# A change to a kernel

A Trainium2 kernel in raw Bass. Each change is traced through the code before it is run; then its result is given, and at the end why.

## The inputs

From the reference program:

~~~python
kernel_name = 'mk_seq_preln_d4_jaxref_r8_9c3d10'
~~~

The reference program's inputs, by name, type and shape:

~~~text
L0_attn_x: float32 [8, 256, 256]
L0_attn_wq: float32 [256, 256]
L0_attn_wk: float32 [256, 256]
L0_attn_wv: float32 [256, 256]
L0_attn_wo: float32 [256, 256]
L0_attn_bo: float32 [256]
L0_ffn_w_gate: float32 [256, 64]
L0_ffn_w_shared_up: float32 [256, 128]
L0_ffn_w_shared_down: float32 [64, 256]
L0_ffn_w_up: float32 [64, 256, 64]
L0_ffn_w_down: float32 [64, 32, 256]
L1_attn_wq: float32 [256, 256]
L1_attn_wk: float32 [256, 256]
L1_attn_wv: float32 [256, 256]
L1_attn_wo: float32 [256, 256]
L1_attn_rel_pos: float32 [127, 8]
L1_ffn_in_gamma: float32 [256]
L1_ffn_in_beta: float32 [256]
L1_ffn_agg_w: float32 [256, 256]
L1_ffn_agg_b: float32 [256]
L1_ffn_pn_gamma: float32 [256]
L1_ffn_pn_beta: float32 [256]
L1_ffn_d1_w: float32 [256, 1024]
L1_ffn_d1_b: float32 [1024]
L1_ffn_d2_w: float32 [1024, 256]
L1_ffn_d2_b: float32 [256]
L1_ffn_bc_w: float32 [256, 256]
L1_ffn_bc_b: float32 [256]
L1_ffn_gate_w: float32 [256, 256]
L1_ffn_gate_b: float32 [256]
L1_ffn_out_gamma: float32 [256]
L1_ffn_out_beta: float32 [256]
L2_attn_wq: float32 [256, 2048]
L2_attn_bq: float32 [2048]
L2_attn_wkv: float32 [256, 1024]
L2_attn_bkv: float32 [1024]
L2_attn_wo: float32 [2048, 256]
L2_ffn_Wsh_up: float32 [2, 256, 128]
L2_ffn_Wsh_down: float32 [2, 128, 256]
L2_ffn_Wrt_up: float32 [16, 256, 128]
L2_ffn_Wrt_down: float32 [16, 128, 256]
L2_ffn_W_router: float32 [256, 16]
L3_attn_Wq: float32 [3072, 256]
L3_attn_Wk: float32 [3072, 256]
L3_attn_Wv: float32 [2048, 256]
L3_attn_Wo: float32 [256, 2048]
L3_ffn_gate_w: float32 [256, 32]
L3_ffn_w_gate: float32 [32, 256, 176]
L3_ffn_w_up: float32 [32, 256, 176]
L3_ffn_w_down: float32 [32, 176, 256]
L3_ffn_sw_gate: float32 [256, 352]
L3_ffn_sw_up: float32 [256, 352]
L3_ffn_sw_down: float32 [352, 256]
~~~

## The kernel

This version passes the check below. Parts that the changes do not touch are left out, as marked.

~~~python
import math
from contextlib import ExitStack
import numpy as np
import concourse.bass as bass
from concourse import mybir
F32 = mybir.dt.float32
F32R = mybir.dt.float32r
BF16 = mybir.dt.bfloat16
I32 = mybir.dt.int32
ALU = mybir.AluOpType
ACT = mybir.ActivationFunctionType
AX = mybir.AxisListType
P = 128
B, S, C = 8, 256, 256
TILES = B * S // P
KT = C // P
QT = S // P
BIG = 3.0e38
MASKED = -1.0e30
BLANK = 336
PAIRS = B // 2
def need(eng, sem, value):
    if isinstance(value, int) and value <= 0:
        return
    eng.wait_ge(sem, value)
class Stage:
    def __init__(self, core):
        self.nc, self.core, self.stack, self.sems = core.nc, core, ExitStack(), []
# ... lines 29 to 36 left out
    def sb(self, name, shape, dtype=F32):
        return self.stack.enter_context(self.nc.sbuf_tensor(self.core.unique(name), shape, dtype))
    def sem(self, name):
        s = self.nc.alloc_semaphore(self.core.unique(name))
        self.sems.append(s)
        return s
class Core:
    def __init__(self, nc, stack):
        self.nc, self.count = nc, 0
        def sb(name, shape, dtype=F32):
            return stack.enter_context(nc.sbuf_tensor(name, shape, dtype))
        self.x = sb("x_sb", [P, TILES, C])
        self.rstd = sb("rstd", [P, TILES])
        self.shift = sb("shift", [P, TILES])
        self.ident = sb("ident_sb", [P, P])
        self.blank = sb("blank", [P, BLANK])
        self.ident_bf = sb("ident_bf", [P, P], BF16)
        self.split = ExitStack()
        self.norm_t_high, self.norm_t_low = (self.split.enter_context(nc.sbuf_tensor(name, [P, KT, TILES * P], F32R))
                                             for name in ("norm_t_high", "norm_t_low"))
        self.bank = [stack.enter_context(nc.psum_tensor(f"bank{i}", [P, 512], F32)) for i in range(8)]
# ... lines 58 to 60 left out
def load_stage(core, x_in, ident_in):
    nc = core.nc
    with Stage(core) as st:
        loaded, zeroed = st.sem("loaded"), st.sem("zeroed")
        with nc.Block() as block:
            @block.gpsimd
# ... lines 67 to 73 stand in the diff
                sp.dma_start(core.ident[:], ident_in).then_inc(loaded, 16)
# ... lines 75 to 88 left out
def norm_stage(core, early_loads=(), depth=4, eps=1e-5, whole=None, normed=None):
    nc, x = core.nc, core.x
    DEPTH, PART, BY_DVE = depth, 2 * QT, B // 2
    with Stage(core) as st:
# ... lines 93 to 101 left out
        bank = core.bank
        def columns(t, b):
            return t[:, :, b * S:(b + 1) * S]
        with nc.Block() as block:
# ... lines 106 to 110 left out
            def _(pool):
                nc.gpsimd.memset(minus_half[:], -0.5).then_inc(pool_step, 1)
                for n in range(TILES // PART):
                    part = slice(n * PART, (n + 1) * PART)
                    pool.wait_ge(meanvar_ready, (n + 1) * PART)
# ... lines 116 to 203 left out
        self.HG, self.G, self.rope, self.causal, self.scale = heads, groups, rope, causal, scale
# ... lines 205 to 208 left out
        at, self.segment, self.parts = 0, {}, []
        for name, width, s in zip(names, widths, scales):
# ... lines 211 to 213 left out
        self.wo_at, self.width = at, at + heads * C
# ... lines 215 to 224 left out
        self.sums = [i for i, p in enumerate(self.pieces) if p[1]]
def wide_attention_stage(core, cfg, w_in, consts_in):
    nc, x, bank = core.nc, core.x, core.bank
# ... lines 228 to 231 left out
    p_bank, s_bank, t_bank, o_bank, y_bank = bank[0:2], bank[2:4], bank[4], bank[5], bank[6:8]
# ... lines 233 to 247 left out
            zeroed = st.sem("zeroed")
# ... lines 249 to 253 left out
            bias = st.sb("bias", [P, G, HG + 1])
# ... lines 255 to 265 left out
        sums = [st.sb("sums", [P, QT]) for _ in range(2)]
        inv = [st.sb("inv", [P, QT]) for _ in range(2)]
# ... lines 268 to 698 left out
        self.scale = -1 / math.sqrt(self.D)
# ... lines 700 to 708 left out
def narrow_attention_stage(core, cfg, w_in, wo_in, rows_in, table_in, bias_in=None, blanks=None):
    nc, x, bank = core.nc, core.x, core.bank
# ... lines 711 to 713 left out
    W = KT * C
# ... lines 715 to 728 left out
        sums = [st.sb("sums", [P, QT, H]) for _ in range(2)]
        probs = [[st.sb("probs", [P, QT, S]) for _ in range(4)] for _ in range(2)]
        probs_t = [[st.sb("probs_t", [P, NB]) for _ in range(4)] for _ in range(2)]
        inv = st.sb("inv", [P, QT, H])
# ... lines 733 to 741 left out
        zeroed, bias_added = st.sem("zeroed"), st.sem("bias_added")
# ... lines 743 to 1033 left out
    def __init__(self, experts, top, groups, gated, act, router, capacity=None):
        self.E, self.top, self.NG, self.gated, self.act = experts, top, groups, gated, act
        self.router, self.capacity = router, capacity
        self.up = (2 if gated else 1) * KT * P
# ... lines 1038 to 1040 left out
        self.width = self.pick_at + P
def route_stage(core, cfg, w_in, gates_t, consts_in, early_loads):
    nc, bank, E = core.nc, core.bank, cfg.E
    FILL = 8 - cfg.top
    CHUNK = 512
# ... lines 1046 to 1051 left out
        logits_t = [st.sb("logits_t", [E, CHUNK]) for _ in range(2)]
        logits = st.sb("logits", [P, TILES, E])
        scored = st.sb("scored", [P, TILES, E])
# ... lines 1055 to 1058 left out
        total, inv, tile_max = (st.sb(n, [P, TILES]) for n in ("total", "inv", "tile_max"))
        gates = st.sb("gates", [P, TILES, P])
        w_loaded, w_high, w_low = st.sem("w_loaded"), st.sem("w_high"), st.sem("w_low")
        t_done, t_copied = st.sem("t_done"), st.sem("t_copied")
        logits_done, logits_ready = st.sem("logits_done"), st.sem("logits_ready")
        scored_ready, chain, gates_ready = st.sem("scored_ready"), st.sem("chain"), st.sem("gates_ready")
        g_done, g_high, g_low = st.sem("g_done"), st.sem("g_high"), st.sem("g_low")
        shifted_ready = st.sem("shifted_ready")
        if cfg.capacity:
            before = st.sb("before", [P, P])
# ... lines 1069 to 1137 left out
                def after(ins):
                    steps[0] += 1
                    ins.then_inc(chain, 1)
                    dve.wait_ge(chain, steps[0])
                def spread(t, n):
                    return t.rearrange("p (t a) -> p t a", a=1).to_broadcast([P, TILES, n])
# ... lines 1144 to 1219 left out
def experts_stage(core, cfg, w_in, gates_t, staged, w_loaded):
    nc, x, bank, NG = core.nc, core.x, core.bank, cfg.NG
    HALF, STEP = TILES * P // 2, 512
    a_bank, up_bank, pick_bank, y_bank = bank[0:2], bank[2], bank[3], bank[4:8]
    with Stage(core) as st:
# ... lines 1225 to 1260 left out
        with nc.Block() as block:
# ... lines 1262 to 1325 left out
            def _(act):
# ... lines 1327 to 1331 left out
                def work(g):
                    for s in range(2):
# ... lines 1334 to 1339 left out
                        nc.scalar.activation(hidden_parts[s][0][:], hidden[s][:], ACT.Copy).then_inc(hidden_high, 1)
# ... lines 1341 to 1344 left out
            def _(dve):
# ... lines 1346 to 1352 left out
                def add_to_x(c):
                    dve.wait_ge(y_done, c + 1)
                    for i, y in enumerate(y_bank):
                        tile = c * TILES // 2 + 2 * i
                        tiles = x[:, tile:tile + 2, :]
                        ins = nc.vector.tensor_tensor(tiles, y[:].rearrange("p (t c) -> p t c", t=2), tiles, ALU.add)
                    ins.then_inc(y_read, 1)
                def work(g):
                    for s in range(2):
# ... lines 1362 to 1366 left out
                        if cfg.gated:
                            dve.wait_ge(up_done, r + 1)
                            nc.vector.tensor_tensor(hidden[s][:], acted[s][:], up_bank[:], ALU.mult).then_inc(gated_ready, 1)
# ... lines 1370 to 1372 left out
                        nc.vector.tensor_tensor(hidden[s][:], source[:], pick_bank[:], ALU.mult).then_inc(hidden_ready, 1)
# ... lines 1374 to 1383 left out
class SparseExperts:
    def __init__(self, experts, top, hidden, gated, act, router, tiles, shared, sums, crowded):
# ... lines 1386 to 1400 stand in the diff
    cfg = scratch.cfg
# ... lines 1402 to 1410 stand in the diff
    def take(self, rows, shape, dtype=F32):
        n = math.prod(shape)
        floats = n if dtype != BF16 else -(-n // 2)
        part = self.tensor[0:rows, self.at:self.at + floats]
        self.at += floats
        if dtype != F32:
            part = part.bitcast(dtype)[:, 0:n]
# ... lines 1418 to 1438 stand in the diff
            self.tile = self.e >= 0
# ... lines 1440 to 1447 left out
    def steps_of(enter, up, turn, leave):
        for first, end in ((0, SHARED), (SHARED, N)):
            for n in range(first, end + 3):
# ... lines 1451 to 1458 stand in the diff
        weights = st.sb("weights", [P, E * W])
        shared = st.sb("shared", [P, max(shared_width, OUT_RING * C)])
        tile_rows = [norm_t[:, i * ROW:(i + 1) * ROW] for i in range(RING)]
        product = [shared[:, i * C:(i + 1) * C] for i in range(OUT_RING)]
        if cfg.crowded:
            rows_at = E * W - TILES * ROW
# ... lines 1465 to 1477 stand in the diff
        chosen = early.take(P, [TILES, E])
        best, slot_best = early.take(P, [TILES, 8]), early.take(P, [TILES, 8])
        total, inv, tile_max = (early.take(P, [TILES]) for _ in range(3))
        earlier = early.take(P, [P])
        earlier_bf, ones_bf = early.take(P, [P], BF16), early.take(P, [P], BF16)
# ... lines 1483 to 1501 stand in the diff
        gate = st.sb("gate", [P, RING])
        x_t = [st.sb("x_t", [P, KT, P]) for _ in range(2)]
        acted = [st.sb("acted", [P, LH]) for _ in range(2)]
# ... lines 1505 to 1511 stand in the diff
        row_normed, rows_ready = st.sem("row_normed"), st.sem("rows_ready")
        dispatched = [st.sem("dispatched") for _ in range(PORTIONS)]
        row_loaded = [st.sem("row_loaded") for _ in range(RING)]
        x_t_done, x_t_copied, gate_ready = st.sem("x_t_done"), st.sem("x_t_copied"), st.sem("gate_ready")
# ... lines 1516 to 1524 stand in the diff
        first_weights = (weights[:, 0:early_weights], weights_in[:, 0:early_weights]) if cfg.crowded else (weights[:], weights_in)
        norm_stage(core, [(router_w[:], router_in, router_loaded)] + [(t[:], source, tables_loaded) for t, source in zip(tables, tables_in)]
                   + [(shared[:, 0:shared_width], shared_in, shared_loaded), (*first_weights, weights_loaded)], whole=norm_kt, normed=normed)
        with nc.Block() as block:
            @block.sync
            def _(sp):
                if cfg.crowded:
                    sp.wait_ge(rows_ready, 1)
# ... lines 1533 to 1562 stand in the diff
                nc.tensor.matmul(count_bank[0:E, 0:P], before_bf[1][:, TILES, :], ones_bf, start=True, stop=True).then_inc(counts_done, 1)
                pe.wait_ge(tiles_ready, 1)
# ... lines 1565 to 1577 stand in the diff
                    for kt in range(KT):
                        ins = nc.tensor.transpose(x_bank[i.e % 2][:, kt * P:(kt + 1) * P], tile_rows[i.e % RING][:, kt * P:(kt + 1) * P],
# ... lines 1580 to 1613 left out
                pe.wait_ge(zeroed, 1)
# ... lines 1615 to 1625 stand in the diff
                    nc.scalar.activation(acted[i.n % 2][:, 0:i.hidden], up_bank[i.n % 2][:, 0:i.hidden], cfg.act)\
                        .then_inc(acted_ready if cfg.gated else hidden_ready, 1)
                def scaled(i):
# ... lines 1629 to 1639 stand in the diff
            def _(dve):
                count = [0]
                def after(ins):
                    count[0] += 1
                    ins.then_inc(chain, 1)
                    dve.wait_ge(chain, count[0])
                def spread(t, n):
                    return t.rearrange("p (t a) -> p t a", a=1).to_broadcast([P, TILES, n])
# ... lines 1648 to 1659 left out
                ins.then_inc(zeroed, 1)
                nc.vector.memset(ones_bf, 1.0)
# ... lines 1662 to 1668 stand in the diff
                    after(nc.vector.memset(group_values[:, :, GROUPS_OF:8], -BIG))
                dve.wait_ge(tables_loaded, 16 * len(tables))
# ... lines 1671 to 1682 stand in the diff
                    choose(group_values, group_replaced, group_chosen, GROUPS_OF, 2)
                    after(nc.vector.tensor_scalar(group_chosen, group_chosen, -MASKED, MASKED, ALU.mult, ALU.add))
# ... lines 1685 to 1702 left out
                dve.wait_ge(scored_ready, 1)
# ... lines 1704 to 1706 left out
                else:
                    after(nc.vector.tensor_tensor(scored, chosen, scored, ALU.mult))
# ... lines 1709 to 1737 stand in the diff
                    nc.vector.scalar_tensor_tensor(picked[:], row[:, SLOTS_AT:SLOTS_AT + E], own_slot[:, i.e:i.e + 1],
                                                   row[:, GATES_AT:GATES_AT + E], ALU.is_equal, ALU.mult,
                                                   accum_out=gate[:, i.e % RING:i.e % RING + 1]).then_inc(gate_ready, 1)
                def gated(i):
                    dve.wait_ge(acted_ready, i.n + 1)
                    need(dve, h_done, i.n - 1)
                    nc.vector.tensor_tensor(hidden[i.n % 2][:, 0:i.hidden], acted[i.n % 2][:, 0:i.hidden],
                                            up_bank[i.n % 2][:, i.hidden:2 * i.hidden], ALU.mult).then_inc(hidden_ready, 1)
# ... lines 1746 to 1750 left out
                def add_shared(i):
# ... lines 1752 to 1781 stand in the diff
    AGG, BC, D1, D2 = 0, KT * C, 2 * KT * C, 2 * KT * C + KT * hidden
    with Stage(core) as st:
# ... lines 1784 to 1786 left out
        rows = st.sb("rows", [B, 6, C])
        columns = st.sb("columns", [P, HB + 2 * KT])
        wide_rows = st.sb("wide_rows", [P, 2, C])
        gate = st.sb("gate", [P, KT, TILES * P])
        last, current, thought, thought_bias = (st.sb(n, [B, C]) for n in ("last", "current", "thought", "thought_bias"))
# ... lines 1792 to 1800 left out
        var_eps, rstd, shift = (st.sb(n, [P, TILES]) for n in ("var_eps", "rstd", "shift"))
        loaded, last_loaded = st.sem("loaded"), st.sem("last_loaded")
        gate_high, gate_low, gate_done, gate_ready = st.sem("gate_high"), st.sem("gate_low"), st.sem("gate_done"), st.sem("gate_ready")
# ... lines 1804 to 1816 left out
        with nc.Block() as block:
# ... lines 1818 to 1940 left out
            def _(dve):
                count = [0]
                def after(ins):
                    count[0] += 1
                    ins.then_inc(chain, 1)
                    dve.wait_ge(chain, count[0])
# ... lines 1947 to 1970 left out
                for n in range(steps):
# ... lines 1972 to 1975 left out
                    nc.vector.tensor_tensor(act_in[:], wide_bank[:, 0:HB * B].rearrange("p (h b) -> p h b", h=HB),
                                            columns[:, 0:HB].rearrange("p (h a) -> p h a", a=1).to_broadcast([P, HB, B]),
                                            ALU.add).then_inc(act_in_ready, 1)
# ... lines 1979 to 1982 left out
                dve.wait_ge(product_done, 2 + 2 * steps)
                nc.vector.tensor_tensor(message_t[:], wide_bank[:, 0:KT * B].rearrange("p (k b) -> p k b", k=KT),
                                        columns[:, HB + KT:HB + 2 * KT].rearrange("p (k a) -> p k a", a=1).to_broadcast([P, KT, B]),
                                        ALU.add).then_inc(message_ready, 1)
# ... lines 1987 to 1999 left out
                def make_shift(b):
                    dve.wait_ge(rstd_ready, b + 1)
                    nc.vector.scalar_tensor_tensor(tiles(shift, b), tiles(meanvar, b)[:, :, 0], -1.0, tiles(rstd, b),
                                                   ALU.mult, ALU.mult).then_inc(shift_ready, 1)
                def finish(b):
# ... lines 2005 to 2009 left out
                    nc.vector.tensor_tensor(tiles(x, b), tiles(x, b), tiles(z, b), ALU.add).then_inc(x_written, 1)
# ... lines 2011 to 2017 left out
def four_layers_kernel(nc, d, out):
    narrow = (NarrowAttention(16, causal=True), NarrowAttention(32, causal=False))
# ... lines 2020 to 2034 stand in the diff
            with Stage(core) as held:
# ... lines 2036 to 2061 left out
    later = np.where(n[None] > n[:, None], np.float32(-MASKED), np.float32(0))
    return np.concatenate([np.zeros((P, P), np.float32), later, np.zeros((P, P), np.float32)], axis=1)
# ... lines 2064 to 2072 left out
    inv = 1.0 / np.float32(10000.0) ** (np.arange(0, 64, 2, dtype=np.float32) / np.float32(64))
# ... lines 2074 to 2076 left out
    scale = np.float32(1 / 8)
# ... lines 2078 to 2095 left out
        blocks.append(np.concatenate(parts, axis=1))
    return np.stack(blocks)
def hidden_groups(ups, down, owner):
    rows = down.shape[0]
    whole = -(-rows // P) * P
# ... lines 2101 to 2104 left out
    for at in range(0, whole, P):
# ... lines 2106 to 2115 left out
    up, down, shared_up, shared_down = get(0, "w_up", "w_down", "w_shared_up", "w_shared_down")
# ... lines 2117 to 2119 left out
def expert_columns(ups, down):
    rows = down.shape[0]
    down = np.concatenate([down, np.zeros((-rows % P, C), down.dtype)])
    return np.concatenate([by_contraction(np.concatenate(ups, axis=1)), by_contraction(down)], axis=1)
def sparse_weights(i):
    up, down, shared_up, shared_down = (i[f"L2_ffn_{n}"] for n in ("Wrt_up", "Wrt_down", "Wsh_up", "Wsh_down"))
    gate_3, up_3, down_3 = (i[f"L3_ffn_{n}"] for n in ("w_gate", "w_up", "w_down"))
    shared_gate_3, shared_up_3, shared_down_3 = (i[f"L3_ffn_{n}"] for n in ("sw_gate", "sw_up", "sw_down"))
    parts = [slice(at, at + 176) for at in (0, 176)]
    return {"experts_2": np.concatenate([expert_columns([up[e]], down[e]) for e in range(16)], axis=1),
# ... lines 2130 to 2142 stand in the diff
    def by_tile(w):
        return w.reshape(KT, P, -1).transpose(1, 0, 2)
    n = np.arange(P)
    bias_2, value_bias_2 = wide_biases_2(i)
    return {
# ... lines 2148 to 2154 left out
        "place_1": head_rows(32)[0], "spread_1": head_rows(32)[1],
# ... lines 2156 to 2164 stand in the diff
        "thought_columns": np.concatenate([thought(w).reshape(-1, P) for w in ("d1_b", "gate_b", "bc_b")]).T,
# ... lines 2166 to 2177 left out
~~~

## The check

Each version is built for the chip and then run in the instruction-level simulator with its race detector on. The run must end, and the outputs must be finite and agree with the reference within bounds. A version can fail by a data race, a semaphore race, a deadlock, NaN or inf, wrong values, a read of memory that it has not written, or a refusal by the build. The simulator fills memory that was never written with NaN and refuses most reads of bytes that still belong to an earlier tile. The race detector takes semaphore waits and drains, with what follows from them, as order. Queue order serves between TensorE's matmuls and transposes, except in the row-tile case below; on another engine it does not order a compute instruction's write after an earlier compute instruction's read, whatever the distance. It also counts as data races, when nothing orders them, two engines on one PSUM bank and 32-partition quadrant, reads included; two matmuls from different row tiles of one tiling mode into one bank and quadrant; and two Pool instructions in which different Q7 cores both read or both write the same 16 partitions, the cores being counted from each operand's start partition. A wait on an engine's compute instruction covers its earlier compute instructions. Most reads of SBUF or PSUM bytes last written under another tensor's name are refused, padding included.

## Change 1, to the kernel above

~~~diff
--- before.py
+++ after.py
@@ -67,7 +67,8 @@
             def _(pool):
                 nc.gpsimd.memset(core.blank[:], 0.0).then_inc(zeroed, 1)
                 pool.wait_ge(zeroed, 1)
-                nc.gpsimd.iota(core.blank[:, C:C + 1].bitcast(I32), [[0, 1]], base=TILES * P, channel_multiplier=1)
+                for at, rows in ((C, 2), (BLANK - 1, 1)):
+                    nc.gpsimd.iota(core.blank[:, at:at + 1].bitcast(I32), [[0, 1]], base=rows * TILES * P, channel_multiplier=1)
             @block.sync
             def _(sp):
                 sp.dma_start(core.x[:], x_in).then_inc(loaded, 16)
@@ -1386,15 +1387,21 @@
         self.E, self.top, self.H, self.gated, self.act = experts, top, hidden, gated, act
         self.router, self.tiles, self.shared, self.sums, self.crowded = router, tiles, shared, sums, crowded
         self.width = self.part_width(hidden)
-        self.row = -(-(C + 1 + 2 * experts) // 16) * 16
+        self.copies = 1 if sums else top
+        self.used = C + 1 + 2 * experts if sums else C + 2
+        self.row = -(-(self.used + (1 if sums else 0)) // 16) * 16
+        self.id_at = self.row - 1 if sums else C
+        assert not sums or self.row == BLANK
     def part_width(self, hidden):
         return KT * hidden * (2 if self.gated else 1) + -(-hidden // P) * C
-SUM_ROWS = TILES * P + P
 class Scratch:
     def __init__(self, core, name, cfg):
         self.cfg = cfg
         self.rows = core.nc.dram_tensor(f"rows_{name}", (cfg.tiles * P, cfg.row), F32).ap()
-        self.sums = [core.nc.dram_tensor(f"sums_{name}_{r}", (SUM_ROWS, C), F32).ap() for r in range(cfg.sums)]
+        if cfg.sums:
+            self.results = [core.nc.dram_tensor(f"sums_{name}_{r}", (TILES * P + P, C), F32).ap() for r in range(cfg.sums)]
+        else:
+            self.results = [core.nc.dram_tensor(f"products_{name}", (cfg.top * TILES * P + P, C), F32).ap()]
         self.blank = core.nc.alloc_semaphore(f"blank_{name}")
         self.WRITES = 1 + cfg.sums
 def write_blanks(core, sp, scratch):
@@ -1402,9 +1409,10 @@
     sp.dma_start(scratch.rows.rearrange("(i p) r -> p i r", p=P),
                  core.blank[:, 0:cfg.row].rearrange("p (a r) -> p a r", a=1).to_broadcast([P, cfg.tiles, cfg.row]))\
         .then_inc(scratch.blank, 16)
-    for s in scratch.sums:
-        sp.dma_start(s.rearrange("(i p) c -> p i c", p=P),
-                     core.blank[:, 0:C].rearrange("p (a c) -> p a c", a=1).to_broadcast([P, SUM_ROWS // P, C])).then_inc(scratch.blank, 16)
+    if cfg.sums:
+        for s in scratch.results:
+            sp.dma_start(s.rearrange("(i p) c -> p i c", p=P),
+                         core.blank[:, 0:C].rearrange("p (a c) -> p a c", a=1).to_broadcast([P, TILES + 1, C])).then_inc(scratch.blank, 16)
 class Arena:
     def __init__(self, tensor, at):
         self.tensor, self.at = tensor, at
@@ -1418,21 +1426,26 @@
         if len(shape) == 2:
             part = part.rearrange("p (a b) -> p a b", a=shape[0])
         return part
+QUARTERS = 4
+QUARTER = P // QUARTERS
 def sparse_stage(core, cfg, router_in, weights_in, shared_in, tables_in, scratch):
     nc, x, bank, E, H, TOP = core.nc, core.x, core.bank, cfg.E, cfg.H, cfg.top
-    NT, ROW, W, SUMS = cfg.tiles, cfg.row, cfg.width, cfg.sums
+    NT, ROW, W, SUMS, COPIES = cfg.tiles, cfg.row, cfg.width, cfg.sums, cfg.copies
+    MOST = TILES
     FILL = 8 - TOP
     GROUPS_OF = 4 if cfg.router == "limited" else 0
-    SLOTS_AT, GATES_AT = C + 1, C + 1 + E
+    SLOTS_AT, GATES_AT, ID_AT, GATE_AT = C + 1, C + 1 + E, cfg.id_at, C + 1
     RING, OUT_RING = 12, 8
+    LANES = SUMS or OUT_RING
     PORTIONS = 4
-    PT = TILES // PORTIONS
     x_bank, up_bank, h_bank, y_bank = bank[0:2], bank[2:4], bank[4:6], bank[6:8]
-    logits, count_bank, place_bank = bank[0][:, 0:TILES * E].rearrange("p (t e) -> p t e", t=TILES), bank[0], bank[1][:, 0:TILES * E]
+    logits_bank, back_bank, place_bank, count_bank, number_bank = bank[0], bank[1], bank[2][:, 0:TILES * E], bank[3], bank[0]
     LH = max(H, max(cfg.shared))
     KL = -(-LH // P)
     shared_at = [sum(cfg.part_width(h) for h in cfg.shared[:i]) for i in range(len(cfg.shared))]
     shared_width = sum(cfg.part_width(h) for h in cfg.shared)
+    sends = [(t, k) for k in range(TOP) for t in range(TILES)] if COPIES > 1 else [(t, k) for t in range(TILES) for k in range(TOP)]
+    PART = len(sends) // PORTIONS
     class Item:
         def __init__(self, n):
             self.n, self.e = n, n - len(cfg.shared) * TILES
@@ -1451,8 +1464,8 @@
                 for work, at in ((enter, n), (up, n - 1), (turn, n - 2), (leave, n - 3)):
                     if work and first <= at < end:
                         work(Item(at))
-    def added_before(e):
-        return 16 * (e // SUMS)
+    def landed(e):
+        return 16 * (e // LANES + 1)
     with Stage(core) as st:
         norm_t = st.sb("norm_t", [P, KT * TILES * P])
         norm_kt = norm_t[:].rearrange("p (k t) -> p k t", k=KT)
@@ -1465,13 +1478,15 @@
             early_weights = (rows_at // W - cfg.crowded) * W
             early, late = Arena(weights, early_weights), Arena(weights, rows_at)
         else:
-            early, late = Arena(st.sb("routing", [P, 6 * 1024]), 0), Arena(st.sb("token_rows", [P, TILES * ROW]), 0)
-        in_weights = min(SUMS, E * W // (TILES * C))
-        sums = [weights[:, i * TILES * C:(i + 1) * TILES * C].rearrange("p (t c) -> p t c", t=TILES) for i in range(in_weights)]
-        sums += [st.sb("sums", [P, TILES, C])[:] for _ in range(in_weights, SUMS)]
+            early, late = Arena(st.sb("routing", [P, 7 * 1024]), 0), Arena(st.sb("token_rows", [P, COPIES * TILES * ROW]), 0)
+        RESULTS = SUMS or TOP
+        assert RESULTS * TILES * C <= E * W
+        results = [weights[:, i * TILES * C:(i + 1) * TILES * C].rearrange("p (t c) -> p t c", t=TILES) for i in range(RESULTS)]
         room = Arena(late.tensor, late.at)
         normed = [room.take(P, [QT, C]) for _ in range(4)]
-        rows = late.take(P, [TILES, ROW])
+        rows = [late.take(P, [TILES, ROW]) for _ in range(COPIES)]
+        logits_t = early.take(P, [4 * P])
+        logits = early.take(P, [TILES, E])
         scored = early.take(P, [TILES, E])
         padded = early.take(P, [TILES, E + FILL])
         replaced = early.take(P, [TILES, E + FILL])
@@ -1483,19 +1498,23 @@
         chosen_bf = early.take(P, [TILES, E], BF16)
         before_bf = [early.take(P, [TILES + 1, E], BF16) for _ in range(2)]
         below_bf = early.take(E, [TILES + 1, E], BF16)
-        steps, below = early.take(E, [TILES]), early.take(E, [2, E])
-        over, tiles_of = early.take(E, [TILES]), early.take(E, [1])
+        steps, below = early.take(E, [MOST]), early.take(E, [2, E])
+        over, tiles_of = early.take(E, [MOST]), early.take(E, [1])
         tiles_bf = early.take(E, [P], BF16)
         past, past_bf, numbers = early.take(E, [1]), early.take(E, [NT], BF16), early.take(E, [NT])
         if GROUPS_OF:
             group_values = early.take(P, [TILES, 8 + 6])
             group_replaced = early.take(P, [TILES, 8 + 6])
             group_chosen = early.take(P, [TILES, GROUPS_OF])
+        if SUMS:
+            slots, gates = rows[0][:, :, SLOTS_AT:SLOTS_AT + E], rows[0][:, :, GATES_AT:GATES_AT + E]
+        else:
+            slots, gates, own = (early.take(P, [TILES, E]) for _ in range(3))
         if cfg.crowded:
             assert early.at <= rows_at and late.at <= E * W
-        router_w = st.sb("router_w", [P, KT, E])
+        router_w = st.sb("router_w", [P, KT, QUARTER])
         own_slot = st.sb("own_slot", [P, NT])
-        token = st.sb("token", [P, TILES], I32)
+        token = st.sb("token", [P, COPIES * TILES], I32)
         expert_at = st.sb("expert_at", [1, NT], I32)
         slot = st.sb("slot", [P, TILES, 8], I32)
         picked = st.sb("picked", [P, E])
@@ -1505,7 +1524,7 @@
         hidden = [st.sb("hidden", [P, KL * P]) for _ in range(2)] if cfg.gated else acted
         hidden_t = [st.sb("hidden_t", [P, KL, P]) for _ in range(2)]
         router_loaded, tables_loaded, weights_loaded = st.sem("router_loaded"), st.sem("tables_loaded"), st.sem("weights_loaded")
-        logits_done, padded_ready = st.sem("logits_done"), st.sem("padded_ready")
+        logits_done, logits_copied, back_done, logits_ready = (st.sem(n) for n in ("logits_done", "logits_copied", "back_done", "logits_ready"))
         shifted_ready, scored_ready, chain, chosen_ready = st.sem("shifted_ready"), st.sem("scored_ready"), st.sem("chain"), st.sem("chosen_ready")
         counts_done, tiles_ready, places_done = st.sem("counts_done"), st.sem("tiles_ready"), st.sem("places_done")
         past_ready, numbers_done, expert_ready = st.sem("past_ready"), st.sem("numbers_done"), st.sem("expert_ready")
@@ -1516,9 +1535,9 @@
         up_done, acted_ready, hidden_ready = st.sem("up_done"), st.sem("acted_ready"), st.sem("hidden_ready")
         h_done, h_copied, y_done = st.sem("h_done"), st.sem("h_copied"), st.sem("y_done")
         shared_added, product_ready = st.sem("shared_added"), st.sem("product_ready")
-        added = [st.sem("added") for _ in range(SUMS)]
-        sums_loaded = [st.sem("sums_loaded") for _ in range(SUMS)]
-        zeroed, sum_added = st.sem("zeroed"), st.sem("sum_added")
+        added = [st.sem("added") for _ in range(LANES)]
+        results_loaded = [st.sem("results_loaded") for _ in range(RESULTS)]
+        zeroed, result_added = st.sem("zeroed"), st.sem("result_added")
         shared_loaded = st.sem("shared_loaded")
         WEIGHT_LOADS = 1 + (1 + PORTIONS if cfg.crowded else 0)
         tables = (earlier, steps, below, numbers, own_slot, token)
@@ -1533,30 +1552,40 @@
                     sp.wait_ge(expert_ready, 1)
                     sp.dma_start(weights[:, early_weights:rows_at], weights_in[:, early_weights:rows_at]).then_inc(weights_loaded, 16)
                 for i in range(PORTIONS):
-                    sp.wait_ge(dispatched[i], 16 * TOP * PT)
+                    sp.wait_ge(dispatched[i], 16 * PART)
                     if cfg.crowded:
-                        at = slice(rows_at + i * PT * ROW, rows_at + (i + 1) * PT * ROW)
+                        at = slice(rows_at + i * TILES // PORTIONS * ROW, rows_at + (i + 1) * TILES // PORTIONS * ROW)
                         sp.dma_start(weights[:, at], weights_in[:, at]).then_inc(weights_loaded, 16)
                 sp.wait_ge(up_done, SHARED)
                 for e in range(NT):
                     if e >= RING:
-                        sp.wait_ge(added[(e - RING) % SUMS], added_before(e - RING) + 16)
+                        sp.wait_ge(added[(e - RING) % LANES], landed(e - RING))
                     sp.dma_start(tile_rows[e % RING], scratch.rows[e * P:(e + 1) * P, :]).then_inc(row_loaded[e % RING], 16)
                 sp.wait_ge(y_done, N)
-                for e in range(NT - SUMS, NT):
-                    r = e % SUMS
-                    sp.wait_ge(added[r], added_before(e) + 16)
-                    sp.dma_start(sums[r], scratch.sums[r][0:TILES * P, :].rearrange("(p t) c -> p t c", p=P)).then_inc(sums_loaded[r], 16)
+                if SUMS:
+                    for e in range(NT - SUMS, NT):
+                        r = e % SUMS
+                        sp.wait_ge(added[r], landed(e))
+                        sp.dma_start(results[r], scratch.results[r][0:TILES * P, :].rearrange("(p t) c -> p t c", p=P)).then_inc(results_loaded[r], 16)
+                else:
+                    for e in range(NT - LANES, NT):
+                        sp.wait_ge(added[e % LANES], landed(e))
+                    for k in range(TOP):
+                        sp.dma_start(results[k], scratch.results[0][k * TILES * P:(k + 1) * TILES * P, :].rearrange("(p t) c -> p t c", p=P))\
+                            .then_inc(results_loaded[k], 16)
             @block.tensor
             def _(pe):
                 pe.wait_ge(router_loaded, 16)
-                for t in range(TILES):
-                    for kt in range(KT):
-                        ins = nc.tensor.matmul(logits[:, t, :], norm_kt[:, kt, t * P:(t + 1) * P], router_w[:, kt, :],
-                                               start=(kt == 0), stop=(kt == KT - 1))
+                for kt in range(KT):
+                    for g in range(QUARTERS):
+                        ins = nc.tensor.matmul(logits_bank[g * QUARTER:(g + 1) * QUARTER, :], router_w[:, kt, :],
+                                               norm_kt[:, kt, g * 4 * P:(g + 1) * 4 * P], start=(kt == 0), stop=(kt == KT - 1))
                 ins.then_inc(logits_done, 1)
+                pe.wait_ge(logits_copied, 1)
+                for j in range(4):
+                    ins = nc.tensor.transpose(back_bank[:, j * P:(j + 1) * P], logits_t[:, j * P:(j + 1) * P], core.ident[:])
+                ins.then_inc(back_done, 1)
                 pe.wait_ge(chosen_ready, 1)
-                pe.wait_ge(scored_ready, 1)
                 chosen_row, before_row, below_row = (t.rearrange("p t e -> p (t e)") for t in (chosen_bf, before_bf[1], below_bf))
                 nc.tensor.matmul(place_bank, earlier_bf, chosen_row, start=True, stop=False)
                 nc.tensor.matmul(place_bank, ones_bf, before_row[:, 0:TILES * E], start=False, stop=False)
@@ -1565,13 +1594,13 @@
                 nc.tensor.matmul(place_bank, tiles_bf, below_row[:, 0:TILES * E], start=False, stop=True).then_inc(places_done, 1)
                 nc.tensor.matmul(count_bank[0:E, P:P + 1], below_bf[:, TILES, :], tiles_bf[:, 0:1], start=True, stop=True).then_inc(places_done, 1)
                 pe.wait_ge(past_ready, 1)
-                nc.tensor.matmul(count_bank[0:1, 2 * P:2 * P + NT], ones_bf[0:E, 0:1], past_bf, start=True, stop=True).then_inc(numbers_done, 1)
+                nc.tensor.matmul(number_bank[0:1, 0:NT], ones_bf[0:E, 0:1], past_bf, start=True, stop=True).then_inc(numbers_done, 1)
                 def transpose_rows(i):
                     if not i.tile:
                         return
                     if i.e == 0:
                         pe.wait_ge(expert_ready, 1)
-                        pe.wait_ge(rows_ready, 1)
+                        pe.wait_ge(rows_ready, COPIES)
                         pe.wait_ge(weights_loaded, 16 * WEIGHT_LOADS)
                     pe.wait_ge(row_loaded[i.e % RING], 16 * (i.e // RING + 1))
                     need(pe, x_t_copied, i.e - 1)
@@ -1615,11 +1644,18 @@
                 steps_of(transpose_rows, up, transpose_hidden, down)
             @block.scalar
             def _(act):
-                act.wait_ge(shifted_ready, 1)
-                nc.scalar.activation(scored, scored, ACT.Exp if cfg.router == "softmax" else ACT.Sigmoid).then_inc(scored_ready, 1)
-                for t in range(TILES):
-                    nc.scalar.activation(rows[:, t, 0:C], x[:, t, :], ACT.Identity, bias=core.shift[:, t:t + 1],
-                                         scale=core.rstd[:, t:t + 1]).then_inc(row_normed, 1)
+                act.wait_ge(logits_done, 1)
+                nc.scalar.activation(logits_t, logits_bank[:], ACT.Copy).then_inc(logits_copied, 1)
+                if cfg.router == "softmax":
+                    act.wait_ge(shifted_ready, 1)
+                    nc.scalar.activation(scored, scored, ACT.Exp).then_inc(scored_ready, 1)
+                else:
+                    act.wait_ge(logits_ready, 1)
+                    nc.scalar.activation(scored, logits, ACT.Sigmoid).then_inc(scored_ready, 1)
+                for k in range(COPIES):
+                    for t in range(TILES):
+                        nc.scalar.activation(rows[k][:, t, 0:C], x[:, t, :], ACT.Identity, bias=core.shift[:, t:t + 1],
+                                             scale=core.rstd[:, t:t + 1]).then_inc(row_normed, 1)
                 def activate(i):
                     act.wait_ge(up_done, i.n + 1)
                     need(act, hidden_ready if cfg.gated else h_done, i.n - 1)
@@ -1629,11 +1665,15 @@
                     if not i.tile:
                         return
                     act.wait_ge(y_done, i.n + 1)
-                    act.wait_ge(gate_ready, i.e + 1)
+                    if SUMS:
+                        act.wait_ge(gate_ready, i.e + 1)
+                        scale = gate[:, i.e % RING:i.e % RING + 1]
+                    else:
+                        act.wait_ge(row_loaded[i.e % RING], 16 * (i.e // RING + 1))
+                        scale = tile_rows[i.e % RING][:, GATE_AT:GATE_AT + 1]
                     if i.e >= OUT_RING:
-                        act.wait_ge(added[(i.e - OUT_RING) % SUMS], added_before(i.e - OUT_RING) + 16)
-                    nc.scalar.activation(product[i.e % OUT_RING], y_bank[i.n % 2][:, 0:C], ACT.Copy, scale=gate[:, i.e % RING:i.e % RING + 1])\
-                        .then_inc(product_ready, 1)
+                        act.wait_ge(added[(i.e - OUT_RING) % LANES], landed(i.e - OUT_RING))
+                    nc.scalar.activation(product[i.e % OUT_RING], y_bank[i.n % 2][:, 0:C], ACT.Copy, scale=scale).then_inc(product_ready, 1)
                 act.wait_ge(zeroed, 1)
                 steps_of(None, activate, None, scaled)
             @block.vector
@@ -1662,7 +1702,8 @@
                 nc.vector.memset(before_bf[0][:, 0, :], 0.0)
                 nc.vector.memset(before_bf[1][:, 0, :], 0.0)
                 nc.vector.memset(picked[:], 0.0)
-                nc.vector.memset(rows[:, :, GATES_AT + E:ROW], 0.0)
+                for r in rows:
+                    nc.vector.memset(r[:, :, cfg.used:ROW], 0.0)
                 nc.vector.memset(padded, BIG)
                 if GROUPS_OF:
                     after(nc.vector.memset(group_values, BIG))
@@ -1671,12 +1712,14 @@
                 nc.vector.tensor_copy(earlier_bf, earlier)
                 nc.vector.tensor_copy(below_bf[:, 0:TILES, :], below[:, 0:1, :].to_broadcast([E, TILES, E]))
                 after(nc.vector.tensor_copy(below_bf[:, TILES, :], below[:, 1, :]))
-                dve.wait_ge(logits_done, 1)
+                dve.wait_ge(back_done, 1)
+                copied = nc.vector.tensor_copy(logits.rearrange("p (g j) e -> p g j e", g=QUARTERS),
+                                            back_bank[:].rearrange("p (j g e) -> p g j e", j=4, g=QUARTERS)[:, :, :, 0:E])
+                copied.then_inc(logits_ready, 1)
+                dve.wait_ge(logits_ready, 1)
                 if cfg.router == "softmax":
                     after(nc.vector.tensor_reduce(tile_max, logits, AX.X, ALU.max))
                     nc.vector.tensor_tensor(scored, logits, spread(tile_max, E), ALU.subtract).then_inc(shifted_ready, 1)
-                else:
-                    nc.vector.tensor_copy(scored, logits).then_inc(shifted_ready, 1)
                 if GROUPS_OF:
                     after(nc.vector.tensor_reduce(group_values[:, :, 0:GROUPS_OF], logits.rearrange("p t (g n) -> p t g n", g=GROUPS_OF),
                                                   AX.X, ALU.max))
@@ -1709,29 +1752,41 @@
                     after(nc.vector.tensor_reduce(total, scored, AX.X, ALU.add))
                 after(nc.vector.reciprocal(inv, total))
                 dve.wait_ge(counts_done, 1)
-                after(nc.vector.tensor_tensor(over, count_bank[0:E, 0:1].to_broadcast([E, TILES]), steps, ALU.is_gt))
+                after(nc.vector.tensor_tensor(over, count_bank[0:E, 0:1].to_broadcast([E, MOST]), steps, ALU.is_gt))
                 after(nc.vector.tensor_reduce(tiles_of, over, AX.X, ALU.add))
                 nc.vector.tensor_copy(tiles_bf, tiles_of.to_broadcast([E, P])).then_inc(tiles_ready, 1)
-                nc.vector.tensor_tensor(rows[:, :, GATES_AT:GATES_AT + E], scored, spread(inv, E), ALU.mult)
-                nc.vector.tensor_copy(rows[:, :, C:C + 1].bitcast(I32), token[:].rearrange("p (t a) -> p t a", a=1))
+                nc.vector.tensor_tensor(gates, scored, spread(inv, E), ALU.mult)
+                for k in range(COPIES):
+                    nc.vector.tensor_copy(rows[k][:, :, ID_AT:ID_AT + 1].bitcast(I32),
+                                          token[:, k * TILES:(k + 1) * TILES].rearrange("p (t a) -> p t a", a=1))
                 dve.wait_ge(places_done, 2)
-                slots = rows[:, :, SLOTS_AT:SLOTS_AT + E]
                 after(nc.vector.scalar_tensor_tensor(slots, place_bank.rearrange("p (t e) -> p t e", t=TILES), 1.0, chosen, ALU.add, ALU.mult))
                 for t in range(TILES):
                     ins = nc.vector.max(slot_best[:, t, :], slots[:, t, :])
                 after(ins)
-                nc.vector.tensor_scalar(slot[:], slot_best, -1.0, None, ALU.add).then_inc(rows_ready, 1)
+                ins = nc.vector.tensor_scalar(slot[:], slot_best, -1.0, None, ALU.add)
+                if SUMS:
+                    ins.then_inc(rows_ready, 1)
+                else:
+                    for k in range(TOP):
+                        after(nc.vector.tensor_tensor(own, slots, slot_best[:, :, k:k + 1].to_broadcast([P, TILES, E]), ALU.is_equal))
+                        after(nc.vector.tensor_tensor(own, own, gates, ALU.mult))
+                        nc.vector.tensor_reduce(rows[k][:, :, GATE_AT:GATE_AT + 1].rearrange("p t a -> p (t a)"), own, AX.X, ALU.add)\
+                            .then_inc(rows_ready, 1)
+                        if k + 1 < TOP:
+                            dve.wait_ge(rows_ready, k + 1)
                 after(nc.vector.tensor_copy(past, count_bank[0:E, P:P + 1]))
                 nc.vector.tensor_tensor(past_bf, numbers, past.to_broadcast([E, NT]), ALU.is_ge).then_inc(past_ready, 1)
                 dve.wait_ge(numbers_done, 1)
-                nc.vector.tensor_scalar(expert_at[:], count_bank[0:1, 2 * P:2 * P + NT], float(E - 1), float(W), ALU.min, ALU.mult)\
-                    .then_inc(expert_ready, 1)
+                nc.vector.tensor_scalar(expert_at[:], number_bank[0:1, 0:NT], float(E - 1), float(W), ALU.min, ALU.mult).then_inc(expert_ready, 1)
                 def copy_rows(i):
                     if not i.tile:
                         return
                     dve.wait_ge(x_t_done, i.e + 1)
                     need(dve, up_done, i.n - 1)
                     nc.vector.tensor_copy(x_t[i.e % 2][:], x_bank[i.e % 2][:, 0:C].rearrange("p (k t) -> p k t", k=KT)).then_inc(x_t_copied, 1)
+                    if not SUMS:
+                        return
                     row = tile_rows[i.e % RING]
                     dve.wait_ge(row_loaded[i.e % RING], 16 * (i.e // RING + 1))
                     need(dve, gate_ready, i.e)
@@ -1752,30 +1807,31 @@
                     if i.tile:
                         return
                     dve.wait_ge(y_done, i.n + 1)
-                    dve.wait_ge(row_normed, i.t + 1)
+                    dve.wait_ge(row_normed, (COPIES - 1) * TILES + i.t + 1)
                     need(dve, shared_added, i.n)
                     nc.vector.tensor_tensor(x[:, i.t, :], y_bank[i.n % 2][:, 0:C], x[:, i.t, :], ALU.add).then_inc(shared_added, 1)
                 steps_of(copy_rows, gated if cfg.gated else None, copy_hidden, add_shared)
-                for n, e in enumerate(range(NT - SUMS, NT)):
-                    dve.wait_ge(sums_loaded[e % SUMS], 16)
+                for n, r in enumerate([e % SUMS for e in range(NT - SUMS, NT)] if SUMS else range(TOP)):
+                    dve.wait_ge(results_loaded[r], 16)
                     need(dve, shared_added, SHARED)
-                    need(dve, sum_added, n)
-                    nc.vector.tensor_tensor(x[:], x[:], sums[e % SUMS], ALU.add).then_inc(sum_added, 1)
+                    need(dve, result_added, n)
+                    nc.vector.tensor_tensor(x[:], x[:], results[r], ALU.add).then_inc(result_added, 1)
             @block.gpsimd
             def _(pool):
                 pool.wait_ge(scratch.blank, 16 * scratch.WRITES)
-                pool.wait_ge(rows_ready, 1)
-                for t in range(TILES):
-                    pool.wait_ge(row_normed, t + 1)
-                    for k in range(TOP):
-                        nc.gpsimd.indirect_dma_start(scratch.rows, bass.IndirectOffsetOnAxis(slot[:, t, k:k + 1], 0), rows[:, t, :], None)\
-                            .then_inc(dispatched[t // PT], 16)
+                for n, (t, k) in enumerate(sends):
+                    copy = k if COPIES > 1 else 0
+                    pool.wait_ge(rows_ready, copy + 1)
+                    pool.wait_ge(row_normed, copy * TILES + t + 1)
+                    nc.gpsimd.indirect_dma_start(scratch.rows, bass.IndirectOffsetOnAxis(slot[:, t, k:k + 1], 0), rows[copy][:, t, :], None)\
+                        .then_inc(dispatched[n // PART], 16)
                 for e in range(NT):
                     pool.wait_ge(product_ready, e + 1)
-                    need(pool, added[e % SUMS], added_before(e))
-                    nc.gpsimd.indirect_dma_start(
-                        scratch.sums[e % SUMS], bass.IndirectOffsetOnAxis(tile_rows[e % RING][:, C:C + 1].bitcast(I32), 0),
-                        product[e % OUT_RING], None, compute_op=ALU.add).then_inc(added[e % SUMS], 16)
+                    if SUMS:
+                        need(pool, added[e % LANES], landed(e) - 16)
+                    ids = tile_rows[e % RING][:, ID_AT:ID_AT + 1].bitcast(I32)
+                    nc.gpsimd.indirect_dma_start(scratch.results[e % len(scratch.results)], bass.IndirectOffsetOnAxis(ids, 0), product[e % OUT_RING], None,
+                                                 compute_op=ALU.add if SUMS else ALU.bypass).then_inc(added[e % LANES], 16)
 def thought_stage(core, w_in, gate_w_in, rows_in, columns_in, wide_rows_in, steps=4, hidden=1024, eps=1e-6):
     nc, x, bank = core.nc, core.x, core.bank
     HB = hidden // P
@@ -2020,15 +2076,15 @@
     wide = {2: WideAttention(4, 4, shared_kv=True, rope=False, causal=True, scale=1 / math.sqrt(P)),
             3: WideAttention(2, 8, shared_kv=False, rope=True, causal=False, scale=1 / math.sqrt(P))}
     experts = {0: Experts(64, 6, d["experts_0"].shape[0], True, ACT.Silu, "sigmoid", capacity=128)}
-    sparse = {2: SparseExperts(16, 2, 128, False, ACT.Gelu, "softmax", 47, (256,), 4, 0),
-              3: SparseExperts(32, 6, 176, True, ACT.Silu, "limited", 127, (176, 176), 3, 4)}
+    sparse = {2: SparseExperts(16, 2, 128, False, ACT.Gelu, "softmax", 47, (256,), 0, 0),
+              3: SparseExperts(32, 6, 176, True, ACT.Silu, "limited", 127, (176, 176), 3, 5)}
     with ExitStack() as stack:
         core = Core(nc, stack)
         scratch = {layer: Scratch(core, layer, cfg) for layer, cfg in sparse.items()}
         load_stage(core, d["x"], d["ident"])
         def sparse_feed_forward(layer):
             sparse_stage(core, sparse[layer], d[f"router_{layer}"], d[f"experts_{layer}"], d[f"shared_{layer}"],
-                         [d["earlier"], d[f"steps_{layer}"], d[f"below_{layer}"], d[f"numbers_{layer}"], d[f"own_slot_{layer}"], d["token"]],
+                         [d["earlier"], d[f"steps_{layer}"], d[f"below_{layer}"], d[f"numbers_{layer}"], d[f"own_slot_{layer}"], d[f"token_{layer}"]],
                          scratch[layer])
         def feed_forward(layer):
             cfg, weights = experts[layer], d[f"experts_{layer}"]
@@ -2130,13 +2186,15 @@
             "shared_2": expert_columns([flat(shared_up)], shared_down.reshape(-1, C)),
             "experts_3": np.concatenate([expert_columns([gate_3[e], up_3[e]], down_3[e]) for e in range(32)], axis=1),
             "shared_3": np.concatenate([expert_columns([shared_gate_3[:, at], shared_up_3[:, at]], shared_down_3[at]) for at in parts], axis=1),
-            **slot_tables(2, 16, 47), **slot_tables(3, 32, 127)}
-def slot_tables(layer, experts, tiles):
+            **slot_tables(2, 16, 47, 2), **slot_tables(3, 32, 127, 1)}
+def slot_tables(layer, experts, tiles, copies):
     e, n = np.arange(experts), np.arange(P)
+    token = np.arange(copies)[None, :, None] * (TILES * P) + np.arange(TILES)[None, None] + n[:, None, None] * TILES
     return {f"steps_{layer}": np.broadcast_to(np.arange(TILES, dtype=np.float32) * P, (experts, TILES)),
             f"below_{layer}": np.stack([(e[:, None] < e) * np.float32(P), (e[:, None] <= e) * np.float32(1)], axis=1).astype(np.float32),
             f"numbers_{layer}": np.broadcast_to(np.arange(tiles, dtype=np.float32), (experts, tiles)),
-            f"own_slot_{layer}": (np.arange(tiles)[None] * P + n[:, None] + 1).astype(np.float32)}
+            f"own_slot_{layer}": (np.arange(tiles)[None] * P + n[:, None] + 1).astype(np.float32),
+            f"token_{layer}": token.reshape(P, -1).astype(np.int32)}
 def layouts(i):
     def thought(n):
         return i[f"L1_ffn_{n}"]
@@ -2156,9 +2214,8 @@
         "relative_1": relative_table(i["L1_attn_rel_pos"]),
         "attention_2": wide_weights_2(i), "bias_2": bias_2, "value_bias_2": value_bias_2, "position": position_encoding(),
         "attention_3": wide_weights_3(i), "rotation": rotation_table(),
-        "router_0": by_tile(i["L0_ffn_w_gate"]), "router_2": by_tile(i["L2_ffn_W_router"]), "router_3": by_tile(i["L3_ffn_gate_w"]),
+        "router_0": by_tile(i["L0_ffn_w_gate"]), "router_2": by_tile(np.pad(i["L2_ffn_W_router"], ((0, 0), (0, 16)))), "router_3": by_tile(i["L3_ffn_gate_w"]),
         **expert_weights(i), **sparse_weights(i),
-        "token": (np.arange(TILES)[None] + n[:, None] * TILES).astype(np.int32),
         "thought_w": np.concatenate([by_contraction(thought(w)) for w in ("agg_w", "bc_w", "d1_w", "d2_w")], axis=1),
         "thought_gate_w": by_tile(thought("gate_w")),
         "thought_rows": np.broadcast_to(np.stack([thought(w) for w in ("in_gamma", "in_beta", "agg_b", "pn_gamma", "pn_beta", "d2_b")]), (B, 6, C)),
~~~

### Trace

1. Hunks in order.
 - `load_stage`: two iotas into `core.blank`, columns C=256 (base 4096) and 335 (base 2048).
 - `SparseExperts`: `copies`, `used`, `row`, `id_at`. `Scratch`: `results` replaces `sums`.
 - `write_blanks`: zeroes `results` only with sums.
 - `sparse_stage` head: constants, bank map, `sends`, `landed`.
 - Arenas: routing 7*1024, COPIES row sets, `results` in `weights`, `logits_t`, `logits`, `slots`, `gates`, `own`.
 - `router_w`, `token`, semaphores `logits_copied`, `back_done`, `logits_ready`, `results_loaded`, `result_added`.
 - SP: `landed` waits, result loads. PE: logits in four column strips, then transposes; `number_bank`.
 - ACT: copies logits, writes `rows[k]`, scale from the row. DVE: memset, id column, `own`, gates.
 - Pool: `sends` loop, scatter with bypass. Host: sums 4 to 0 on layer 2, crowded 4 to 5 on layer 3, token tables, padded `router_2`.

2. Blanks. Pool waits on `zeroed` before the iotas, and they write disjoint columns. Layer 2: used=258, row=272, id_at=256, so padding ids are 4096+p, inside 4096+128 rows. Layer 3: used=256+1+64=321, row=ceil(322/16)*16=336=BLANK, id_at=335, padding ids 2048+p, inside 2176 rows. The assert holds. `WRITES = 1 + cfg.sums` matches the DMAs: 1 and 4.

3. Space. Layer 2: W=2*128+256=512, E*W=8192, and two results of 4096 floats fit exactly; the two separate `sums` tensors (32 KiB) go, while routing gains 4 KiB and the rows grow from 16*304 to 2*16*272 floats, about 15 KiB. Net smaller. Layer 3: W=704+512=1216, E*W=38912, rows_at=38912-5376=33536, early_weights=(27-5)*1216=26752. The arena has 6784 floats. The takes add up to about 5633: logits_t, logits, scored and chosen 2048, padded and replaced 1088, the bf16 tables about 1200, group tables 512, the rest small. Crowded=5 closes the space assert.

4. Logits. `logits_bank[g * QUARTER:(g + 1) * QUARTER, :]` has M=32 and N=512. Does the `start` of strip g=1 clear the bits of strip 0 between kt=0 and kt=1? The Trainium skill's PSUM page makes the zero region the bank times the written quadrants; each strip is its own quadrant, so no. All strips share one row range (K=128), so no second row tile exists. ACT waits `logits_done`, PE waits `logits_copied`. Back column j*128+g*32+e maps to tile 4g+j, and the destination `(g j)` agrees. Layer 2 reads 0:16 of the padded 32.

5. Bank reuse. Bank 0 takes `number_bank` after `past_ready`; ACT's read was waited on through `logits_copied`. Bank 1 was read by DVE before `logits_ready`, and `transpose_rows` reaches it after `expert_ready`. Banks 2 and 3 become `up_bank` after PE has waited `past_ready`, whose DVE instruction follows the reads of `place_bank` and the `after`-waited `past` copy. The removed PE wait on `scored_ready` protects no printed PE operand: `chosen_bf` is covered by `chosen_ready`. Closed.

6. Layer 2 rows, column by column. 0:256 from ACT, 256 from the token copy, 257 from the `tensor_reduce`, 258:272 from the memset. Complete. `own` is rewritten for k=1 only after `dve.wait_ge(rows_ready, 1)`. Pool waits `rows_ready` copy+1 and `row_normed` copy*16+t+1. `gates` is covered by later chain waits. Ids are k*2048+p*16+t, so rows 0:4096 of `products_2` are each written once before the loads, which wait all eight lanes.

7. Layer 2 scatter order. `if SUMS: need(pool, added...)` no longer applies here. Can two scatters hit one row? Real ids are distinct, but padding rows of tiles e and e+1 both carry 4096+p at equal p, and lanes e%8 differ. Only e and e-8 are ordered, through `act.wait_ge(added[(i.e - OUT_RING) % LANES], landed(...))`. Those two DMAs write the same unread DRAM bytes unordered. Whether the detector resolves an indirect destination row by row cannot be told from these lines; the values are never read. This stays a possible race.

8. Layer 3 rows, column by column. `rows[0][:, :, ...]` with ROW=336:
 - 0:256 by ACT (`rows[k][:, t, 0:C]`);
 - SLOTS_AT=C+1=257, so slots fill 257:289;
 - GATES_AT=289, so gates fill 289:321;
 - `nc.vector.memset(r[:, :, cfg.used:ROW], 0.0)` fills 321:336;
 - the token copy goes to `ID_AT:ID_AT + 1` = 335.
 Who writes column 256? Before the change the token copy wrote `C:C + 1`. That write has moved to 335, and `used` still counts the column at C. No printed line writes it.

9. Does something else fill it? The rows live in `weights` from float 33536. The first load writes `weights[:, 0:early_weights]`, that is 0:26752; the second writes 26752:33536; the load over the rows waits `dispatched[i]`, after the scatter's read. `normed` overlays the same start with 4*512=2048 floats, so it may touch column 256 of the first tiles: tile t sits at t*336+256, which is 256 for t=0 and 1936 for t=5, but 2272 for t=6 and 5296 for t=15. Tiles 6 to 15 lie beyond it. The left-out DVE lines before `zeroed` are unchanged code, which had no need to write a column the token copy already wrote.

10. Is the hole read? Pool issues `indirect_dma_start(scratch.rows, ..., rows[copy][:, t, :], None)`, the full 336 columns. At t=6 (n=36..41) the source includes column 256, which under the name `weights` was never written. No wait can help, since the write is missing. The later users of the loaded rows read only 0:256, 257:321 and 335, so the value itself would not spoil a result; the read is what fails.

11. Remaining places. SP portions: 96 sends over 4 is PART=24, which is four tiles with k inner, so each crowded weight load covers rows already sent. Lane counts `landed(e)` give 16 at e=0 and 16*(126//3+1)=688 at e=126. `results_loaded` is one load each. These close.

12. Ranking. The padding-row overlap on layer 2 comes earlier but depends on how indirect writes are checked. The unwritten column 256 of layer 3's rows, read by the dispatch from tile 6 on, happens on every schedule. The forecast is a refusal of that read.

Verdict before the run: it reads memory that it has not written, or goes out of bounds (chance of passing: 12 in 100).

### Result

The version failed with a data race.

~~~text
RaceCondition: Single-core race (core 0)
WRITE(products_2) without proper synchronization with prior op WRITE(products_2) that updates added_515 to 16, but this WRITE only waited on added_515 >= 0. Both are SDMA packets (numbered per (queue, engine) ring, over the whole run, in the order their producers registered them): prior is packet #34 on SWDGE queue 0 (qPoolDynamic) engine 13; current is packet #36 on SWDGE queue 0 (qPoolDynamic) engine 13: same ring (engine 13), but no packet from #34 up to (not including) #36 carries DMB or WB, and a bit on the later packet itself orders nothing before it. Remedy: DMB or WB on the earlier pac [cut]
Prior Instruction I-24421 :  PL DMACopy out=[dt.float32@products_2_set:[[256, 4224], [1, 256]]] in=[dt.float32@shared_451_set+512:[[2048, 128], [1, 256]], dt.int32@norm_t_449_set+800:[[4096, 128], [1, 1]], R[Pool_last_index_24419]] queue=qPoolDynamic mode=Copy oob_is_err=True cce_op=AluOpType.bypass single_packet=False ant_dge_precooked=False  update:S[added_515]+=16
Current Instruction I-24429 :  PL DMACopy out=[dt.float32@products_2_set:[[256, 4224], [1, 256]]] in=[dt.float32@shared_451_set+1024:[[2048, 128], [1, 256]], dt.int32@norm_t_449_set+1344:[[4096, 128], [1, 1]], R[Pool_last_index_24427]] queue=qPoolDynamic mode=Copy oob_is_err=True cce_op=AluOpType.bypass single_packet=False ant_dge_precooked=False  update:S[added_517]+=16
~~~

## Trying a fix

Step 7 found it: both writes put padding rows into `products_2`. Offsets 512 and 1024 of `shared_451` with 800 and 1344 of `norm_t_449` make them e=2 and e=4, on lanes `added_515` and `added_517`. Padding ids must differ per lane. Steps 8 to 10's column 256 is mended too.

~~~diff
--- before.py
+++ after.py
@@ -19,4 +19,5 @@
 MASKED = -1.0e30
 BLANK = 336
+PADS = 8
 PAIRS = B // 2
 def need(eng, sem, value):
@@ -68,6 +69,6 @@
                 nc.gpsimd.memset(core.blank[:], 0.0).then_inc(zeroed, 1)
                 pool.wait_ge(zeroed, 1)
-                for at, rows in ((C, 2), (BLANK - 1, 1)):
-                    nc.gpsimd.iota(core.blank[:, at:at + 1].bitcast(I32), [[0, 1]], base=rows * TILES * P, channel_multiplier=1)
+                nc.gpsimd.iota(core.blank[:, C:C + PADS].bitcast(I32), [[P, PADS]], base=2 * TILES * P, channel_multiplier=1)
+                nc.gpsimd.iota(core.blank[:, BLANK - 1:BLANK].bitcast(I32), [[0, 1]], base=TILES * P, channel_multiplier=1)
             @block.sync
             def _(sp):
@@ -1402,13 +1403,18 @@
             self.results = [core.nc.dram_tensor(f"sums_{name}_{r}", (TILES * P + P, C), F32).ap() for r in range(cfg.sums)]
         else:
-            self.results = [core.nc.dram_tensor(f"products_{name}", (cfg.top * TILES * P + P, C), F32).ap()]
+            assert cfg.top == 2
+            self.results = [core.nc.dram_tensor(f"products_{name}", (cfg.top * TILES * P + PADS * P, C), F32).ap()]
         self.blank = core.nc.alloc_semaphore(f"blank_{name}")
-        self.WRITES = 1 + cfg.sums
+        self.WRITES = 1 + cfg.sums if cfg.sums else cfg.tiles
 def write_blanks(core, sp, scratch):
     cfg = scratch.cfg
-    sp.dma_start(scratch.rows.rearrange("(i p) r -> p i r", p=P),
-                 core.blank[:, 0:cfg.row].rearrange("p (a r) -> p a r", a=1).to_broadcast([P, cfg.tiles, cfg.row]))\
-        .then_inc(scratch.blank, 16)
-    if cfg.sums:
+    if not cfg.sums:
+        for i in range(cfg.tiles):
+            at = i % PADS
+            sp.dma_start(scratch.rows[i * P:(i + 1) * P, :], core.blank[:, at:at + cfg.row]).then_inc(scratch.blank, 16)
+    else:
+        sp.dma_start(scratch.rows.rearrange("(i p) r -> p i r", p=P),
+                     core.blank[:, 0:cfg.row].rearrange("p (a r) -> p a r", a=1).to_broadcast([P, cfg.tiles, cfg.row]))\
+            .then_inc(scratch.blank, 16)
         for s in scratch.results:
             sp.dma_start(s.rearrange("(i p) c -> p i c", p=P),
@@ -1436,5 +1442,5 @@
     GROUPS_OF = 4 if cfg.router == "limited" else 0
     SLOTS_AT, GATES_AT, ID_AT, GATE_AT = C + 1, C + 1 + E, cfg.id_at, C + 1
-    RING, OUT_RING = 12, 8
+    RING, OUT_RING = 12, PADS
     LANES = SUMS or OUT_RING
     PORTIONS = 4
@@ -1705,4 +1711,6 @@
                 for r in rows:
                     nc.vector.memset(r[:, :, cfg.used:ROW], 0.0)
+                if SUMS:
+                    nc.vector.memset(rows[0][:, :, C:C + 1], 0.0)
                 nc.vector.memset(padded, BIG)
                 if GROUPS_OF:
~~~

Tiles of different lanes now carry padding ids 128 rows apart, and tiles of one lane are ordered by the product ring's wait. Column 256 of layer 3 is written before `rows_ready`. New risks: the eight-column iota, 47 blank writes counting to 752, id bit patterns read as tiny floats in padding rows, and left-out uses of `core.blank`. Layer 3 has not yet been reached, so another fault may still be hidden there. Chance of passing: 72 in 100.

The patched version passed the check.

The pass confirms that padding ids 128 rows apart per lane, with the product ring's wait inside a lane, cure the overlap without a new wait between lanes; the patched version was not run on a chip. "Padding ids must differ per lane" is too strong: a wait would also do. The single blank-row DMA of layer 2 becomes 47, with id bits in padding rows. Column 256's memset was not tested alone.

## Why change 1 failed

The deciding rule comes from the check: two DMAs that write the same bytes need an order from semaphore waits or drains between them, whether or not the bytes are read. The Trainium skill's DMA page agrees that one engine does not order two DMAs. Before the change each sums tensor had that wait on its own scatters. The change drops it on layer 2 and sends every tile's scatter to `products_2`, with the same 128 padding ids for all tiles.

On a chip (not run) no harm follows from this overlap by the code: only rows 0:4096 are loaded into `results`, so the contested rows are never read. The checker alone objects.

The trace in hindsight. Step 7 reached the place and let it go: "Whether the detector resolves an indirect destination row by row cannot be told", and "the values are never read". The check exempts no unread bytes. A detector taking the whole tensor would also object, so both readings led to a race. The patched version still leaves scatters of different lanes into `products_2` unordered and passes, so the detector does go by rows. Its "Only e and e-8 are ordered" is also too narrow: ACT's waits come in order, so they cover every tile eight or more back.

Step 12 then ranked it as merely possible. Arithmetic made it certain: 47*128 = 6016 rows hold 32*128 = 4096 real ones, leaving 1920 padding rows on 128 ids, an average of 15 tiles for each p, so some p has at least 15. Among 47 tiles at most six can stand eight or more apart, so some pair is unordered. The overlap also comes before layer 3, as step 12 itself says, yet its forecast went to layer 3.

The layer 3 hole of steps 8 to 10 was not reached in the failing run. The patched version fills column 256 with a memset, so its pass does not show whether the hole alone would have been refused.

To carry over. When accumulating scatters into separate, serialised tensors become plain scatters into one tensor, list the padding ids as well as the real ones and check that any two DMAs sharing an id have a wait between them. Rows nobody reads still count for this race detector.
